# A change to a kernel

A Trainium2 kernel in raw Bass. Each change is traced through the code before it is run; then its result is given, and at the end why.

## The inputs

From the reference program:

~~~python
kernel_name = 'mk_xattn_seq_d2_seqx_r4_2b42ea'
~~~

The reference program's inputs, by name, type and shape:

~~~text
x: float32 [16, 256, 512]
ctx_2048: float32 [16, 256, 512]
mask_BxS2_bf1: bool [16, 256]
L0_xattn_ln1_w: float32 [512]
L0_xattn_ln1_b: float32 [512]
L0_xattn_ln2_w: float32 [512]
L0_xattn_ln2_b: float32 [512]
L0_xattn_maa_x: float32 [512]
L0_xattn_maa_w1: float32 [512, 160]
L0_xattn_maa_w2: float32 [5, 32, 512]
L0_xattn_maa_stack: float32 [5, 512]
L0_xattn_time_decay: float32 [512]
L0_xattn_decay_w1: float32 [512, 64]
L0_xattn_decay_w2: float32 [64, 512]
L0_xattn_faaaa: float32 [32, 16]
L0_xattn_Wr: float32 [512, 512]
L0_xattn_Wk: float32 [512, 512]
L0_xattn_Wv: float32 [512, 512]
L0_xattn_Wg: float32 [512, 512]
L0_xattn_Wo: float32 [512, 512]
L0_xattn_gn_w: float32 [512]
L0_xattn_gn_b: float32 [512]
L0_xattn_ffn_maa_k: float32 [512]
L0_xattn_ffn_maa_r: float32 [512]
L0_xattn_ffn_Wk: float32 [512, 512]
L0_xattn_ffn_Wr: float32 [512, 512]
L0_xattn_ffn_Wv: float32 [512, 512]
L1_xattn_ln1_w: float32 [512]
L1_xattn_ln1_b: float32 [512]
L1_xattn_q_w: float32 [512, 512]
L1_xattn_q_b: float32 [512]
L1_xattn_k_w: float32 [512, 512]
L1_xattn_k_b: float32 [512]
L1_xattn_v_w: float32 [512, 512]
L1_xattn_v_b: float32 [512]
L1_xattn_cproj_w: float32 [512, 512]
L1_xattn_cproj_b: float32 [512]
L1_xattn_ln2_w: float32 [512]
L1_xattn_ln2_b: float32 [512]
L1_xattn_fc_w: float32 [512, 2048]
L1_xattn_fc_b: float32 [2048]
L1_xattn_proj_w: float32 [2048, 512]
L1_xattn_proj_b: float32 [512]
~~~

## The kernel

This version passes the check below. Parts that the changes do not touch are left out, as marked.

~~~python
from contextlib import ExitStack
import concourse.bass as bass
from concourse import mybir
F32 = mybir.dt.float32
F32R = mybir.dt.float32r
U8 = mybir.dt.uint8
ALU = mybir.AluOpType
ACT = mybir.ActivationFunctionType
B, T, E = 16, 256, 512
EC = E // 128
TJ = T // 128
S = 16
MAA, NG, DEC = 32, 5, 64
AH, HD = 16, 32
INNER = 4 * E
FC = INNER // 128
EPS = 1e-5
SCALE = HD ** -0.5
# ... lines 19 to 29 left out
        self.sem, self.names, self.per = sem, names, len(names)
    def count(self, b, name):
        return b * self.per + self.names.index(name) + 1
def later(b):
    return not isinstance(b, int) or b > 0
def build(nc, x, prev1, prev2, s0, ctxt, mask, vec_a, w_a, maa1, maa2, maa2b, dec1, dec2,
          vec_b, vec_m, w_b, fc_b, rows_b, ident, blocks, sel_in, sel_out, scratch, scratch2, out):
    ctx = ExitStack()
    with ctx:
        def sem(name):
            return ctx.enter_context(nc.semaphore(name))
        def steps(name, names):
            return Steps(sem(name), names)
        def sb(c, name, shape, dt=F32):
            return c.enter_context(nc.sbuf_tensor(name, shape, dt))
        W = sb(ctx, "W", [128, 6, EC, E])
        idn = sb(ctx, "idn", [128, 128])
# ... lines 47 to 49 left out
        Wf = sb(ca, "Wf", [128, 2, EC, E])
# ... lines 51 to 53 left out
        m2 = sb(ca, "m2", [128, E])
        m2b = sb(ca, "m2b", [MAA, E])
        d1 = sb(ca, "d1", [128, EC, DEC])
        d2 = sb(ca, "d2", [DEC, E])
# ... lines 58 to 61 left out
        x_t = sb(ca, "x_t", [128, TJ, E])
# ... lines 63 to 92 left out
        x1 = sb(ca, "x1", [128, TJ, E])
# ... lines 94 to 98 left out
        xl = sb(ca, "xl", [128, TJ, E])
# ... lines 100 to 115 left out
        halves = ["a", "b"]
        cs = range(EC)
        X_PE = steps("X_PE", ["turn_a", "turn_b", "hid"] + [f"mix{g}{h}" for g in range(NG) for h in halves])
# ... lines 119 to 121 left out
        X_POOL = steps("X_POOL", ["eps", "rstd"] + [f"x5{g}{h}" for g in range(NG) for h in halves])
# ... lines 123 to 141 left out
        N_PE = steps("N_PE", [f"var{h}" for h in halves])
        N_ACT = steps("N_ACT", [f"sd{h}" for h in halves])
        N_DVE = steps("N_DVE", ["rstd", "norm", "affine", "gate"])
        K_PE = steps("K_PE", ["wo0", "wo1", "turn_a", "turn_b"] + [f"fk{h}" for h in halves]
                     + ["fr0", "fr1", "fv0", "fv1"])
        K_ACT = steps("K_ACT", [f"xn{c}" for c in cs] + [f"{n}{h}" for h in halves for n in ("relu", "kk")]
# ... lines 148 to 152 left out
        def sp_x(sp, b):
            if later(b):
                sp.wait_ge(X_DVE.sem, X_DVE.count(b - 1, "prev"))
            if later(b):
                sp.wait_ge(X_PE.sem, X_PE.count(b - 1, "turn_b"))
# ... lines 158 to 173 left out
        def x_pe1(pe, b):
            pe.wait_ge(X_DVE.sem, X_DVE.count(b, "norm"))
            for h in range(2):
# ... lines 177 to 182 left out
                for c in (2 * h, 2 * h + 1):
                    for j in range(TJ):
                        o = (c % 2) * T + j * 128
                        last = pe.transpose(XB[h][:, o:o + 128], x_t[:, j, c * 128:(c + 1) * 128], idn[:, :])
# ... lines 187 to 195 left out
        def x_pe2(pe, b, g):
            if g == 0:
                pe.wait_ge(X_ACT.sem, X_ACT.count(b, "h2"))
            for h in range(2):
                if g:
                    pe.wait_ge(X_DVE.sem, X_DVE.count(b, f"mix{g - 1}{2 * h + 1}"))
                for c in (2 * h, 2 * h + 1):
                    wt = m2[MAA * g:MAA * (g + 1), c * 128:(c + 1) * 128] if g < 4 else m2b[:, c * 128:(c + 1) * 128]
                    hid = h1[MAA * g:MAA * (g + 1), :] if g < 4 else h2[:, :]
                    last = pe.matmul(XB[h][:, (c % 2) * T:(c % 2 + 1) * T], wt, hid, start=True, stop=True)
                last.then_inc(X_PE.sem, 1)
        def x_act1(act, b):
# ... lines 208 to 211 left out
            for c in cs:
                act.wait_ge(X_PE.sem, X_PE.count(b, "turn_a" if c < 2 else "turn_b"))
                act.activation(xn[:, c, 1:T + 1], XB[c // 2][:, (c % 2) * T:(c % 2 + 1) * T], ACT.Identity,
                               bias=vcol("ln1_b", c), scale=vcol("ln1_w", c)).then_inc(X_ACT.sem, 1)
        def x_act_hid(act, b):
            if later(b):
                act.wait_ge(X_PE.sem, X_PE.count(b - 1, f"mix{NG - 1}b"))
            act.wait_ge(X_PE.sem, X_PE.count(b, "hid"))
# ... lines 220 to 235 left out
        def x_dve_norm(dve, b):
            dve.wait_ge(X_POOL.sem, X_POOL.count(b, "rstd"))
            dve.wait_ge(X_DVE.sem, X_DVE.count(b, "mean"))
            for j in range(TJ):
                last = dve.tensor_scalar(x_t[:, j, :], x_t[:, j, :], mv[:, j, 0:1], rstd[:, j:j + 1],
                                         ALU.subtract, ALU.mult)
            last.then_inc(X_DVE.sem, 1)
        def x_dve_shift(dve, b):
# ... lines 244 to 248 left out
            dve.tensor_tensor(sx[:, :, :], xn[:, :, 0:T], xn[:, :, 1:T + 1], ALU.subtract).then_inc(X_DVE.sem, 1)
        def x_dve_xx(dve, b):
# ... lines 251 to 253 left out
            for c in cs:
                dve.scalar_tensor_tensor(xx[:, c, :], sx[:, c, :], vcol("maa_x", c), xn[:, c, 1:T + 1],
                                         ALU.mult, ALU.add).then_inc(X_DVE.sem, 1)
        def x_dve2(dve, b, g):
# ... lines 258 to 263 left out
            for c in cs:
                if c % 2 == 0:
                    dve.wait_ge(X_PE.sem, X_PE.count(b, f"mix{g}{halves[c // 2]}"))
                dve.scalar_tensor_tensor(x5[:, g, c, :], XB[c // 2][:, (c % 2) * T:(c % 2 + 1) * T],
                                         va[:, VA.index("maa_k") + g, c:c + 1], sx[:, c, :],
                                         ALU.add, ALU.mult).then_inc(X_DVE.sem, 1)
        def x_pool1(pool, b):
# ... lines 271 to 276 left out
            pool.tensor_scalar(ve[:, :], mv[:, :, 1], 1.0, EPS, ALU.mult, ALU.add).then_inc(X_POOL.sem, 1)
# ... lines 278 to 284 left out
        def project(pe, bank, half, wt, g, c):
            for i in cs:
                last = pe.matmul(bank[:, half * T:(half + 1) * T], W[:, wt, i, c * 128:(c + 1) * 128],
# ... lines 288 to 310 left out
        def p_act(act, b, c):
# ... lines 312 to 326 left out
            act.activation(w_[:, c, :], ez[:, :], ACT.Exp, scale=-1.0).then_inc(P_ACT.sem, 1)
            act.activation(k_[:, c, :], PB[0][:, 0:T], ACT.Copy).then_inc(P_ACT.sem, 1)
        def p_act_vr(act, b, c):
            act.wait_ge(P_PE.sem, P_PE.count(b, f"vr{c}"))
            act.activation(v_[:, c, :], PB[1][:, 0:T], ACT.Copy).then_inc(P_ACT.sem, 1)
# ... lines 332 to 335 left out
            act.activation(vhi[:, c, :], PB[1][:, 0:T], ACT.Copy).then_inc(P_ACT.sem, 1)
            if later(b):
                act.wait_ge(S_POOL.sem, S_POOL.count(b - 1, f"rs{c}{S // 2 - 1}"))
            act.activation(r_[:, c, :], PB[1][:, T:2 * T], ACT.Copy).then_inc(P_ACT.sem, 1)
        def p_dve(dve, b, c):
# ... lines 341 to 343 left out
            dve.tensor_tensor(vlo[:, c, :], v_[:, c, :], vhi[:, c, :].bitcast(F32), ALU.subtract)\
# ... lines 345 to 349 left out
        def g_act(act, b, h):
# ... lines 351 to 355 left out
            act.wait_ge(G_PE.sem, G_PE.count(b, f"g{halves[h]}"))
            act.activation(th[:, :, :], PB[h][:, :].rearrange("p (c t) -> p c t", c=2), ACT.Tanh, scale=0.5)\
               .then_inc(G_ACT.sem, 1)
        def g_dve(dve, b, h):
# ... lines 360 to 362 left out
            dve.wait_ge(G_ACT.sem, G_ACT.count(b, f"th{halves[h]}"))
            dve.scalar_tensor_tensor(g2[:, 2 * h:2 * h + 2, :], th[:, :, :], 1.0,
                                     PB[h][:, :].rearrange("p (c t) -> p c t", c=2), ALU.add, ALU.mult)\
# ... lines 366 to 406 left out
        def s_dve(dve, b, c, e):
# ... lines 408 to 413 left out
            if e == BONUS:
# ... lines 415 to 419 left out
                dve.tensor_tensor(zv[:, :], value_bank(c, e)[:, 0:T], v_[:, c, :], ALU.mult).then_inc(S_DVE.sem, 1)
# ... lines 421 to 425 left out
            dve.tensor_tensor(kv[:, e % 2], value_bank(c, e)[:, :].rearrange("p (e t) -> p e t", e=2),
                              k_[:, c, :].unsqueeze(1).broadcast_to([128, 2, T]), ALU.mult)\
# ... lines 428 to 436 left out
            for n in range(2):
                d = 2 * e + n
                last = dve.tensor_tensor_scan(st[:, e % 2, n, 1:T + 1], w_[:, c, :], kv[:, e % 2, n, :],
                                              s0t[:, c, d:d + 1], ALU.mult, ALU.add)
            last.then_inc(S_DVE.sem, 1)
            if e == 1:
# ... lines 443 to 447 left out
                dve.scalar_tensor_tensor(ru[:, :], r_[:, c, :], vcol("bonus", c), k_[:, c, :], ALU.mult, ALU.mult)\
                   .then_inc(S_DVE.sem, 1)
        def s_pool(pool, b, c, q):
# ... lines 451 to 473 left out
            pool.tensor_tensor(rs[:, q % 2], st[:, q % 2, :, 0:T],
                               r_[:, c, :].unsqueeze(1).broadcast_to([128, 2, T]), ALU.mult)\
                .then_inc(S_POOL.sem, 1)
        def s_act(act, b, c, e):
# ... lines 478 to 485 left out
            act.activation(att[:, c, :], AB[:, 0:T], ACT.Copy).then_inc(S_ACT.sem, 1)
# ... lines 487 to 498 left out
        def n_act(act, b, h):
            act.wait_ge(N_PE.sem, N_PE.count(b, f"var{halves[h]}"))
            act.activation(sq[:, 2 * h:2 * h + 2, :], KB[:, :].rearrange("p (c t) -> p c t", c=2), ACT.Sqrt,
                           bias=small[:, 0:1]).then_inc(N_ACT.sem, 1)
        def n_dve(dve, b):
            dve.wait_ge(N_ACT.sem, N_ACT.count(b, "sdb"))
            dve.reciprocal(sq[:, :, :], sq[:, :, :]).then_inc(N_DVE.sem, 1)
            dve.wait_ge(N_DVE.sem, N_DVE.count(b, "rstd"))
            dve.tensor_tensor(att[:, :, :], att[:, :, :], sq[:, :, :], ALU.mult).then_inc(N_DVE.sem, 1)
            dve.wait_ge(N_DVE.sem, N_DVE.count(b, "norm"))
            for c in cs:
                last = dve.tensor_scalar(att[:, c, :], att[:, c, :], half_gn[:, 0, c:c + 1], half_gn[:, 1, c:c + 1],
                                         ALU.mult, ALU.add)
# ... lines 512 to 514 left out
            dve.tensor_tensor(att[:, :, :], att[:, :, :], g2[:, :, :], ALU.mult).then_inc(N_DVE.sem, 1)
# ... lines 516 to 525 left out
        def k_pe2(pe, b):
            pe.wait_ge(K_DVE.sem, K_DVE.count(b, "norm"))
            for h in range(2):
                if h:
                    pe.wait_ge(K_ACT.sem, K_ACT.count(b, "xn1"))
                for c in (2 * h, 2 * h + 1):
                    for j in range(TJ):
                        o = (c % 2) * T + j * 128
                        last = pe.transpose(KB[:, o:o + 128], xl[:, j, c * 128:(c + 1) * 128], idn[:, :])
# ... lines 535 to 563 left out
        def k_act1(act, b):
            if later(b):
                act.wait_ge(K_DVE.sem, K_DVE.count(b - 1, "xr"))
            for c in cs:
                act.wait_ge(K_PE.sem, K_PE.count(b, "turn_a" if c < 2 else "turn_b"))
                act.activation(xn2[:, c, 1:T + 1], KB[:, (c % 2) * T:(c % 2 + 1) * T], ACT.Identity,
                               bias=vcol("ln2_b", c), scale=vcol("ln2_w", c)).then_inc(K_ACT.sem, 1)
        def k_act_fk(act, b, h):
# ... lines 572 to 575 left out
            act.wait_ge(K_PE.sem, K_PE.count(b, f"fk{halves[h]}"))
            act.activation(kh, KB[:, :].rearrange("p (c t) -> p c t", c=2), ACT.Relu).then_inc(K_ACT.sem, 1)
            act.wait_ge(K_ACT.sem, K_ACT.count(b, f"relu{halves[h]}"))
            act.activation(kh, kh, ACT.Square).then_inc(K_ACT.sem, 1)
        def k_act_fr(act, b, j):
            act.wait_ge(K_PE.sem, K_PE.count(b, f"fr{j}"))
            act.activation(tr[:, j, :], KB[:, :], ACT.Tanh, scale=0.5).then_inc(K_ACT.sem, 1)
# ... lines 583 to 597 left out
        def k_dve_norm(dve, b):
            dve.wait_ge(K_DVE.sem, K_DVE.count(b, "mean"))
            dve.wait_ge(K_POOL.sem, K_POOL.count(b, "rstd"))
            for j in range(TJ):
                last = dve.tensor_scalar(xl[:, j, :], x1[:, j, :], mv2[:, j, 0:1], rstd2[:, j:j + 1],
                                         ALU.subtract, ALU.mult)
            last.then_inc(K_DVE.sem, 1)
        def k_dve2(dve, b):
# ... lines 606 to 608 left out
            dve.tensor_tensor(sx2, xn2[:, :, 0:T], xn2[:, :, 1:T + 1], ALU.subtract).then_inc(K_DVE.sem, 1)
# ... lines 610 to 614 left out
            for name, dst in (("ffn_maa_k", xk), ("ffn_maa_r", xr)):
                for c in cs:
                    last = dve.scalar_tensor_tensor(dst[:, c, :], sx2[:, c, :], vcol(name, c), xn2[:, c, 1:T + 1],
                                                    ALU.mult, ALU.add)
                last.then_inc(K_DVE.sem, 1)
        def k_dve_fv(dve, b, j):
            dve.wait_ge(K_ACT.sem, K_ACT.count(b, f"th{j}"))
            dve.wait_ge(K_PE.sem, K_PE.count(b, f"fv{j}"))
            dve.scalar_tensor_tensor(tr[:, j, :], tr[:, j, :], 1.0, KB[:, :], ALU.add, ALU.mult)\
               .then_inc(K_DVE.sem, 1)
            dve.wait_ge(K_DVE.sem, K_DVE.count(b, f"rv{j}"))
            dve.scalar_tensor_tensor(tr[:, j, :], tr[:, j, :], 0.5, x1[:, j, :], ALU.mult, ALU.add)\
               .then_inc(K_DVE.sem, 1)
        def k_pool(pool, b):
# ... lines 629 to 632 left out
            pool.tensor_scalar(ve2[:, :], mv2[:, :, 1], 1.0, EPS, ALU.mult, ALU.add).then_inc(K_POOL.sem, 1)
# ... lines 634 to 647 left out
        def round_a(eng, p, i, lag):
            def do(name, ahead, *more):
                b = i + ahead
                if name in p and (not isinstance(b, int) or 0 <= b < B):
                    p[name](eng, b, *more)
# ... lines 653 to 655 left out
            for slot in range(-1, len(elements) + lag):
                if 0 <= slot < len(elements):
                    do("S", 0, *elements[slot])
                for name, ahead, *more in SLOTS.get(slot - lag, ()):
                    do(name, ahead, *more)
            for name, ahead, *more in TAIL:
                do(name, ahead, *more)
        def phase_a(eng, p, lag=0):
            def do(name, b, *more):
                if name in p:
                    p[name](eng, b, *more)
# ... lines 667 to 684 left out
            round_a(eng, p, 0, lag)
            round_a(eng, p, 1, lag)
            with eng.Fori(2, B - 2) as i:
                round_a(eng, p, i, lag)
            round_a(eng, p, B - 2, lag)
            do("first_b", B - 1)
            round_a(eng, p, B - 1, lag)
            do("x1", B - 1)
            for name, *more in (("wo", 0), ("wo", 1), ("k_stat",), ("k_norm",), ("k_turn",), ("k_shift",),
                                ("fk", 0), ("fk", 1), ("fr", 0), ("fr", 1), ("fv", 0), ("fv", 1), ("save",)):
                do(name, B - 1, *more)
        a_done = [X_PE, X_ACT, X_DVE, X_POOL, P_PE, P_ACT, P_DVE, G_PE, G_ACT, G_DVE, S_PE, S_DVE, S_POOL,
                  S_ACT, N_PE, N_ACT, N_DVE, K_PE, K_ACT, K_DVE, K_POOL]
        def end_a(eng):
            for s in a_done:
                eng.wait_ge(s.sem, B * s.per)
            eng.wait_ge(saved, 16 * B)
        ca.close()
        cb = ctx.enter_context(ExitStack())
        WQH = sb(cb, "WQH", [128, 4, EC, E], F32R)
        WQL = sb(cb, "WQL", [128, 4, EC, E], F32R)
        vb = sb(cb, "vb", [128, len(VB), EC])
        rows = sb(cb, "rows", [128, 2, E])
        mhalf_b = sb(cb, "mhalf_b", [128, TJ])
        h_in = sb(cb, "h_in", [128, TJ, E])
        cx = sb(cb, "cx", [128, EC, T])
        cxh = sb(cb, "cxh", [128, EC, T], F32R)
        cxl = sb(cb, "cxl", [128, EC, T], F32R)
        mk8 = sb(cb, "mk8", [128, T], U8)
        mneg = sb(cb, "mneg", [128, T])
        bstat = sb(cb, "bstat", [128, TJ, 6])
        bmv = sb(cb, "bmv", [128, TJ, 2])
        bve = sb(cb, "bve", [128, TJ])
        brstd = sb(cb, "brstd", [128, TJ])
        hn = sb(cb, "hn", [128, EC, T])
        hnl = sb(cb, "hnl", [128, EC, T], F32R)
        hnh = sb(cb, "hnh", [128, EC, T], F32R)
# ... lines 722 to 735 stand in the diff
        hb = sb(cb, "hb", [128, TJ, E])
        b_in1 = sem("b_in1")
        m_in = sem("m_in")
        q_in = sem("q_in")
        hc_in = sem("hc_in")
        hb_in = sem("hb_in")
        hid_out = sem("hid_out")
        b_const = sem("b_const")
        split_hi = sem("split_hi")
        split_lo = sem("split_lo")
        hs = range(AH)
        L_PE = steps("L_PE", ["turn_a", "turn_b", "k_a", "q_a", "k_b", "q_b"])
        L_ACT = steps("L_ACT", ["cxh"] + [f"{n}{c}" for c in cs for n in ("hn", "hnh")]
                      + ["k0", "k1", "q0", "q1", "k2", "k3", "q2", "q3"])
        L_DVE = steps("L_DVE", ["stat", "mean", "norm", "cxl", "hnl", "mask"])
# ... lines 751 to 763 stand in the diff
        def bcol(name, c):
            return vb[:, VB.index(name), c:c + 1]
        def thirds(pe, dst, high, low, moving_high, moving_low, start, stop):
            pe.matmul(dst, high, moving_high, start=start, stop=False)
            pe.matmul(dst, high, moving_low, start=False, stop=False)
            return pe.matmul(dst, low, moving_high, start=False, stop=stop)
        def sp_hc(sp, b):
            if later(b):
                sp.wait_ge(L_DVE.sem, L_DVE.count(b - 1, "mask"))
            sp.dma_start(h_in[:, :, :], scratch[b].rearrange("(j p) e -> p j e", p=128)).then_inc(hc_in, 16)
            sp.dma_start(cx[:, :, :], ctxt[b].rearrange("(c p) t -> p c t", p=128)).then_inc(hc_in, 16)
            sp.dma_start(mk8[:, :], mask[b].partition_broadcast(128)).then_inc(hc_in, 16)
        def l_pe(pe, b):
# ... lines 777 to 784 stand in the diff
                        o = (c % 2) * T + j * 128
                        last = pe.transpose(LB[h][:, o:o + 128], h_in[:, j, c * 128:(c + 1) * 128], idn[:, :])
                last.then_inc(L_PE.sem, 1)
        def l_pe_qk(pe, b, slot, c):
            if c == 0:
                pe.wait_ge(L_ACT.sem, L_ACT.count(b, "hnh3"))
                pe.wait_ge(L_DVE.sem, L_DVE.count(b, ("hnl", "cxl")[slot]))
            elif c == 2:
                pe.wait_ge(L_ACT.sem, L_ACT.count(b, f"{'qk'[slot]}1"))
            for i in cs:
                wc = slice(c * 128, (c + 1) * 128)
                last = thirds(pe, LB[slot][:, (c % 2) * T:(c % 2 + 1) * T], WQH[:, slot, i, wc], WQL[:, slot, i, wc],
                              (hnh, cxh)[slot][:, i, :], (hnl, cxl)[slot][:, i, :], i == 0, i == EC - 1)
            if c % 2:
                last.then_inc(L_PE.sem, 1)
        def l_pe_v(pe, b, j, half):
            if half == 0:
                pe.wait_ge(L_ACT.sem, L_ACT.count(b, f"{'qk'[j]}3"))
            for c in (2 * half, 2 * half + 1):
                tok = slice(j * 128, (j + 1) * 128)
                last = thirds(pe, LB[j][:, :], cxh[:, c, tok], cxl[:, c, tok], WQH[:, 2, c, :], WQL[:, 2, c, :],
                              c == 0, c == EC - 1)
            if half:
                last.then_inc(V_PE.sem, 1)
        def l_act(act, b):
            act.wait_ge(hc_in, 48 * b + 48)
            if later(b):
                act.wait_ge(V_PE.sem, V_PE.count(b - 1, "v0"))
            act.activation(cxh[:, :, :], cx[:, :, :], ACT.Copy).then_inc(L_ACT.sem, 1)
        def l_act_turn(act, b):
# ... lines 815 to 818 left out
            for c in cs:
                act.wait_ge(L_PE.sem, L_PE.count(b, f"turn_{halves[c // 2]}"))
                for dst in (hn[:, c, :], hnh[:, c, :]):
                    act.activation(dst, LB[c // 2][:, (c % 2) * T:(c % 2 + 1) * T], ACT.Identity,
                                   bias=bcol("ln1_b", c), scale=bcol("ln1_w", c)).then_inc(L_ACT.sem, 1)
        def l_act_qk(act, b, slot, h):
            if later(b):
                act.wait_ge(A_PE.sem, A_PE.count(b - 1, f"s{8 * h + 7}"))
            act.wait_ge(L_PE.sem, L_PE.count(b, f"{'qk'[slot]}_{halves[h]}"))
            for n in (2 * h, 2 * h + 1):
                act.activation((qt, kt)[slot][:, n, :], LB[slot][:, (n % 2) * T:(n % 2 + 1) * T], ACT.Identity,
                               bias=bcol(("q_b", "k_b")[slot], n)).then_inc(L_ACT.sem, 1)
# ... lines 831 to 844 left out
        def l_dve_norm(dve, b):
            dve.wait_ge(L_DVE.sem, L_DVE.count(b, "mean"))
            dve.wait_ge(L_POOL.sem, L_POOL.count(b, "rstd"))
            for j in range(TJ):
                last = dve.tensor_scalar(h_in[:, j, :], h_in[:, j, :], bmv[:, j, 0:1], brstd[:, j:j + 1],
                                         ALU.subtract, ALU.mult)
            last.then_inc(L_DVE.sem, 1)
        def l_dve_low_cx(dve, b):
            if later(b):
                dve.wait_ge(V_PE.sem, V_PE.count(b - 1, "v0"))
            dve.wait_ge(L_ACT.sem, L_ACT.count(b, "cxh"))
            dve.tensor_tensor(cxl[:, :, :], cx[:, :, :], cxh[:, :, :].bitcast(F32), ALU.subtract)\
               .then_inc(L_DVE.sem, 1)
        def l_dve_low(dve, b):
# ... lines 859 to 861 left out
            dve.tensor_tensor(hnl[:, :, :], hn[:, :, :], hnh[:, :, :].bitcast(F32), ALU.subtract)\
               .then_inc(L_DVE.sem, 1)
        def l_dve_mask(dve, b):
            if later(b):
                dve.wait_ge(A_DVE.sem, A_DVE.count(b - 1, f"m{AH - 1}"))
            dve.tensor_scalar(mneg[:, :], mk8[:, :], 0.0, MASKED, ALU.is_equal, ALU.mult).then_inc(L_DVE.sem, 1)
        def l_dve_v(dve, b, j, half):
            if half == 0:
                return
            if j == 1:
                if later(b):
                    dve.wait_ge(A_PE.sem, A_PE.count(b - 1, f"o{AH - 1}"))
            dve.wait_ge(V_PE.sem, V_PE.count(b, f"v{j}"))
            dve.tensor_tensor(vt[:, j, :], LB[j][:, :], rows[:, 0, :], ALU.add).then_inc(V_DVE.sem, 1)
        def l_pool(pool, b):
# ... lines 877 to 880 left out
            pool.tensor_scalar(bve[:, :], bmv[:, :, 1], 1.0, EPS, ALU.mult, ALU.add).then_inc(L_POOL.sem, 1)
            pool.wait_ge(L_POOL.sem, L_POOL.count(b, "eps"))
            pool.tensor_tensor(brstd[:, :], bve[:, :], mhalf_b[:, :], ALU.pow).then_inc(L_POOL.sem, 1)
        def head(h):
            return h // 4, 32 * (h % 4)
        def a_pe(pe, b, h):
            if h == 0:
                pe.wait_ge(L_ACT.sem, L_ACT.count(b, "q1"))
            if h == AH // 2:
                pe.wait_ge(L_ACT.sem, L_ACT.count(b, "q1"))
            if h == AH // 2:
                pe.wait_ge(L_ACT.sem, L_ACT.count(b, f"q{EC - 1}"))
            if h < AH:
                c, p = head(h)
                if h >= 2:
                    pe.wait_ge(A_DVE.sem, A_DVE.count(b, f"m{h - 2}"))
                else:
                    if later(b):
                        pe.wait_ge(A_DVE.sem, A_DVE.count(b - 1, f"m{AH - 2 + h}"))
                for j in range(TJ):
# ... lines 901 to 930 stand in the diff
                dve.wait_ge(A_PE.sem, A_PE.count(b, f"s{h}"))
                if h >= NSC:
                    dve.wait_ge(A_ACT.sem, A_ACT.count(b, f"e{h - NSC}"))
                else:
                    if later(b):
                        dve.wait_ge(A_ACT.sem, A_ACT.count(b - 1, f"e{AH - 1}"))
                if h == 0:
                    dve.wait_ge(L_DVE.sem, L_DVE.count(b, "mask"))
                alone(dve, passed)
                for j in range(TJ):
                    last = dve.tensor_tensor_reduce(out=sc[:, h % NSC, j, :], in0=SB[h % 2][:, j * T:(j + 1) * T],
                                                    in1=mneg[:, :], scale=1.0, scalar=MASKED, op0=ALU.add, op1=ALU.max,
                                                    accum_out=mx[:, h % 2, j:j + 1])
                last.then_inc(A_DVE.sem, 1)
                dve.wait_ge(A_DVE.sem, A_DVE.count(b, f"m{h}"))
# ... lines 946 to 964 stand in the diff
                sp.wait_ge(hid_out, 16 * b)
            sp.dma_start(hb[:, :, :], scratch[b].rearrange("(j p) e -> p j e", p=128)).then_inc(hb_in, 16)
# ... lines 967 to 1013 stand in the diff
                return
            if j == 0:
# ... lines 1016 to 1043 stand in the diff
                b = i + ahead
                if name in p and (not isinstance(b, int) or 0 <= b < B):
# ... lines 1046 to 1053 stand in the diff
        def phase_b(eng, p, lag=0):
            def do(name, b, *more):
                if name in p:
                    p[name](eng, b, *more)
            for name, *more in (("hc",), ("L_stat",), ("L_norm",), ("L_cx",), ("L_turn",), ("L_low",), ("L_qk", 1, 0), ("L_qk", 1, 1),
                                ("E_qk", 1, 0), ("L_qk", 0, 0), ("L_qk", 0, 1), ("E_qk", 0, 0), ("L_qk", 1, 2),
                                ("L_qk", 1, 3), ("E_qk", 1, 1), ("L_qk", 0, 2), ("L_qk", 0, 3), ("E_qk", 0, 1), ("L_mask",)):
                do(name, 0, *more)
            round_b(eng, p, 0, lag)
            round_b(eng, p, 1, lag)
# ... lines 1064 to 1070 stand in the diff
        def end_b(eng):
            for s in b_done:
                eng.wait_ge(s.sem, B * s.per)
            eng.wait_ge(hid_out, 16 * B)
        cb.close()
        cc = ctx.enter_context(ExitStack())
        WMH = sb(cc, "WMH", [128, 8, EC, E], F32R)
        WML = sb(cc, "WML", [128, 8, EC, E], F32R)
        vm = sb(cc, "vm", [128, len(VM), EC])
        fcb = sb(cc, "fcb", [128, FC])
        pbias = sb(cc, "pbias", [128, E])
        mhalf_m = sb(cc, "mhalf_m", [128, TJ])
        hm = sb(cc, "hm", [128, TJ, E])
# ... lines 1084 to 1094 left out
        hp = sb(cc, "hp", [128, TJ, E])
# ... lines 1096 to 1105 left out
        M_PE = steps("M_PE", ["turn_a", "turn_b"])
# ... lines 1107 to 1120 left out
        def sp_hm(sp, b):
            if later(b):
                sp.wait_ge(M_PE.sem, M_PE.count(b - 1, "turn_b"))
# ... lines 1124 to 1138 left out
        def m_pool(pool, b):
# ... lines 1140 to 1143 left out
            pool.tensor_scalar(mve[:, :], mmv[:, :, 1], 1.0, EPS, ALU.mult, ALU.add).then_inc(M_POOL.sem, 1)
            pool.wait_ge(M_POOL.sem, M_POOL.count(b, "eps"))
            pool.tensor_tensor(mrstd[:, :], mve[:, :], mhalf_m[:, :], ALU.pow).then_inc(M_POOL.sem, 1)
        def m_dve_norm(dve, b):
            dve.wait_ge(M_DVE.sem, M_DVE.count(b, "mean"))
            dve.wait_ge(M_POOL.sem, M_POOL.count(b, "rstd"))
            for j in range(TJ):
                last = dve.tensor_scalar(hm[:, j, :], hm[:, j, :], mmv[:, j, 0:1], mrstd[:, j:j + 1],
                                         ALU.subtract, ALU.mult)
            last.then_inc(M_DVE.sem, 1)
        def m_pe(pe, b):
# ... lines 1155 to 1157 left out
            for h in range(2):
                for c in (2 * h, 2 * h + 1):
                    for j in range(TJ):
                        o = (c % 2) * T + j * 128
                        last = pe.transpose(MB[h][:, o:o + 128], hm[:, j, c * 128:(c + 1) * 128], idn[:, :])
                last.then_inc(M_PE.sem, 1)
        def m_act(act, b):
            if later(b):
                act.wait_ge(Y_DVE.sem, Y_DVE.count(b - 1, "low"))
            for c in cs:
                act.wait_ge(M_PE.sem, M_PE.count(b, f"turn_{halves[c // 2]}"))
                act.activation(y[:, c, :], MB[c // 2][:, (c % 2) * T:(c % 2 + 1) * T], ACT.Identity,
                               bias=vm[:, 1, c:c + 1], scale=vm[:, 0, c:c + 1]).then_inc(M_ACT.sem, 1)
        def y_act(act, b):
# ... lines 1172 to 1174 left out
            act.activation(yh[:, :, :], y[:, :, :], ACT.Copy).then_inc(Y_ACT.sem, 1)
        def y_dve(dve, b):
            dve.wait_ge(Y_ACT.sem, Y_ACT.count(b, "high"))
            dve.tensor_tensor(yl[:, :, :], y[:, :, :], yh[:, :, :].bitcast(F32), ALU.subtract).then_inc(Y_DVE.sem, 1)
        def f_pe(pe, b, c):
# ... lines 1180 to 1186 left out
            q, wc = c // 4, slice((c % 4) * 128, (c % 4 + 1) * 128)
# ... lines 1188 to 1200 left out
        def f_dve(dve, b, c):
# ... lines 1202 to 1209 left out
            dve.tensor_tensor(gll[:, c % RING, :], gl[:, c % 2, :], glh[:, c % RING, :].bitcast(F32), ALU.subtract)\
               .then_inc(F_DVE.sem, 1)
        def o_pe(pe, b, c):
# ... lines 1213 to 1216 left out
            for j in range(TJ):
                tok = slice(j * 128, (j + 1) * 128)
# ... lines 1219 to 1221 left out
        def o_pool(pool, b):
            pool.wait_ge(hp_in, 16 * b + 16)
            pool.tensor_tensor(hp[:, :, :], hp[:, :, :], pbias[:, :].unsqueeze(1).broadcast_to([128, TJ, E]), ALU.add)\
# ... lines 1225 to 1238 left out
        def round_c(eng, p, i):
            def do(name, ahead, *more):
                b = i + ahead
                if name in p and (not isinstance(b, int) or 0 <= b < B):
                    p[name](eng, b, *more)
# ... lines 1244 to 1253 left out
        def phase_c(eng, p):
# ... lines 1255 to 1258 left out
            with eng.Fori(1, B - 1) as i:
                round_c(eng, p, i)
            round_c(eng, p, B - 1)
# ... lines 1262 to 1264 left out
        loads_a += [(va[:, :, :], vec_a), (m1[:, :, :], maa1.rearrange("(c p) n -> p c n", p=128)), (m2[:, :], maa2),
                    (m2b[:, :], maa2b), (d1[:, :, :], dec1.rearrange("(c p) n -> p c n", p=128)), (d2[:, :], dec2),
                    (idn[:, :], ident), (blk[:, :, :], blocks), (seli32, sel_in), (selo[:, :, :], sel_out)]
# ... lines 1268 to 1271 left out
        def sp_first_b(sp, b):
            sp.wait_ge(G_PE.sem, G_PE.count(b, "gb"))
            for dst, src in loads_q:
                sp.dma_start(dst, src).then_inc(q_in, 16)
        @block.sync
        def _(sp):
            for dst, src in reversed(loads_a):
                sp.dma_start(dst, src).then_inc(weights_in, 16)
            phase_a(sp, {"x": sp_x, "s0": sp_s0, "x1": sp_x1, "save": sp_save, "first_b": sp_first_b})
            end_a(sp)
            for dst, src in loads_b:
                sp.dma_start(dst, src).then_inc(b_in1, 16)
            for n, (dst, src) in enumerate(loads_m[:6]):
                if n == 2:
                    sp.wait_ge(split_lo, len(QKVO))
                sp.dma_start(dst, src).then_inc(m_in, 16)
            phase_b(sp, {"hc": sp_hc, "hb": sp_hb, "hid": sp_hid})
            end_b(sp)
            for dst, src in loads_c:
                sp.dma_start(dst, src).then_inc(c_in, 16)
            sp.wait_ge(msplit_lo, 2)
            for dst, src in loads_m[6:]:
                sp.dma_start(dst, src).then_inc(m_in2, 16)
            phase_c(sp, {"hm": sp_hm, "hp": sp_hp, "out": sp_out})
            sp.wait_ge(stored, 16 * B)
        @block.scalar
        def _(act):
            act.wait_ge(weights_in, 16 * len(loads_a))
            act.wait_ge(const_ready, 4)
            phase_a(act, {"X_turn": x_act1, "X_hid": x_act_hid, "P_zk": p_act, "P_vr": p_act_vr, "G": g_act,
                          "S": s_act, "N": n_act, "k_turn": k_act1, "fk": k_act_fk, "fr": k_act_fr})
            end_a(act)
            act.wait_ge(q_in, 16 * len(loads_q))
# ... lines 1305 to 1311 stand in the diff
                if n == 6:
                    act.wait_ge(m_in2, 32)
                act.activation(WMH[:, n], W[:, RAW_AT[n]], ACT.Copy).then_inc(msplit_hi, 1)
            act.wait_ge(c_in, 16 * len(loads_c))
            phase_c(act, {"M_turn": m_act, "Y": y_act, "F": f_act})
        @block.vector
        def _(dve):
            dve.wait_ge(weights_in, 16 * len(loads_a))
            dve.tensor_scalar(half_gn[:, 0:1, :], va[:, VA.index("gn_w"):VA.index("gn_w") + 1, :], 0.5, None, ALU.mult)\
               .then_inc(const_ready, 1)
            dve.tensor_scalar(half_gn[:, 1:2, :], va[:, VA.index("gn_b"):VA.index("gn_b") + 1, :], 0.5, None, ALU.mult)\
               .then_inc(const_ready, 1)
            dve.tensor_copy(seli[:, :, :], seli32).then_inc(const_ready, 1)
            dve.memset(small[:, 0:1], EPS).then_inc(const_ready, 1)
            dve.wait_ge(const_ready, 4)
            phase_a(dve, {"X_stat": x_dve1, "X_norm": x_dve_norm, "X_shift": x_dve_shift, "X_xx": x_dve_xx,
                          "X_mix": x_dve2, "P_vr": p_dve, "G_out": g_dve, "S": s_dve, "N_out": n_dve,
                          "wo": k_dve_wo, "k_stat": k_dve_stat, "k_norm": k_dve_norm, "k_shift": k_dve2,
                          "fv": k_dve_fv}, LAG)
            end_a(dve)
            for n, w in enumerate(QKVO):
                dve.wait_ge(split_hi, n + 1)
# ... lines 1334 to 1340 stand in the diff
                dve.tensor_tensor(WML[:, n], W[:, RAW_AT[n]], WMH[:, n].bitcast(F32), ALU.subtract)\
                   .then_inc(msplit_lo, 1)
            phase_c(dve, {"M_stat": m_dve_stat, "M_norm": m_dve_norm, "Y": y_dve, "F": f_dve, "out": o_dve})
        @block.gpsimd
        def _(pool):
            pool.memset(mhalf[:, :], -0.5).then_inc(b_const, 1)
            pool.wait_ge(b_const, 1)
            pool.wait_ge(weights_in, 16 * len(loads_a))
            phase_a(pool, {"X_stat": x_pool1, "X_mix": x_pool2, "S": s_pool, "k_stat": k_pool}, LAG)
            end_a(pool)
            pool.memset(mhalf_b[:, :], -0.5).then_inc(b_const, 1)
            pool.wait_ge(b_const, 2)
            pool.wait_ge(b_in1, 16 * len(loads_b))
            phase_b(pool, {"L_stat": l_pool, "C_hb": c_pool})
            end_b(pool)
            pool.memset(mhalf_m[:, :], -0.5).then_inc(b_const, 1)
            pool.wait_ge(b_const, 3)
            pool.wait_ge(c_in, 16 * len(loads_c))
            phase_c(pool, {"M_stat": m_pool, "hp": o_pool})
        @block.tensor
        def _(pe):
            pe.wait_ge(weights_in, 16 * len(loads_a))
            pe.wait_ge(const_ready, 4)
            phase_a(pe, {"X_turn": x_pe1, "X_hid": x_pe_hid, "X_mix": x_pe2, "P_zk": p_pe, "P_vr": p_pe_vr,
                         "G": g_pe, "S": s_pe, "S_begin": s_pe_begin, "N": n_pe, "wo": k_pe_wo, "k_turn": k_pe2,
# ... lines 1366 to 1372 stand in the diff
            phase_c(pe, {"M_turn": m_pe, "F": f_pe, "O": o_pe})
def kernel(**inputs):
    import numpy as np
    import concourse.bacc as bacc
    from concourse.bass_utils import run_bass_kernel_spmd
    a = {k: np.asarray(v) for k, v in inputs.items()}
    def l0(n):
        return a["L0_xattn_" + n]
    def l1(n):
        return a["L1_xattn_" + n]
    def cols(vectors):
        return np.ascontiguousarray(np.stack([v.reshape(EC, 128).T for v in vectors], axis=1))
# ... lines 1385 to 1390 left out
    arrays = {
        "x": a["x"],
        "prev1": np.ascontiguousarray(ctx_[:, 1, :].reshape(B, EC, 128).transpose(0, 2, 1)),
        "prev2": np.ascontiguousarray(ctx_[:, 0, :].reshape(B, EC, 128).transpose(0, 2, 1)),
        "s0": np.ascontiguousarray(ctx_[:, 2:2 + S, :].reshape(B, EC, 128, S).transpose(0, 2, 1, 3).reshape(B, 128, EC * S)),
        "ctxt": np.ascontiguousarray(ctx_.transpose(0, 2, 1)),
        "mask": a["mask_BxS2_bf1"].view(np.uint8),
        "vec_a": cols([l0("ln1_w"), l0("ln1_b"), l0("maa_x"), *l0("maa_stack"), l0("time_decay"),
                       l0("faaaa").reshape(E), l0("gn_w"), l0("gn_b"), l0("ln2_w"), l0("ln2_b"),
# ... lines 1400 to 1402 left out
        "maa2": np.ascontiguousarray(l0("maa_w2")[:4].reshape(4 * MAA, E)),
# ... lines 1404 to 1408 left out
        "w_b": np.stack([l1("q_w"), l1("k_w"), l1("v_w"), l1("cproj_w")]
                        + [np.ascontiguousarray(l1("fc_w")[:, n * E:(n + 1) * E]) for n in range(4)]
                        + [l1("proj_w")[n * E:(n + 1) * E] for n in range(4)]),
# ... lines 1412 to 1422 left out
    scratch = nc.dram_tensor("scratch", (B, T, E), F32, kind="Internal").ap()
    scratch2 = nc.dram_tensor("scratch2", (B, T, E), F32, kind="Internal").ap()
    out = nc.dram_tensor("out_0", (B, T, E), F32, kind="ExternalOutput").ap()
# ... lines 1426 to 1428 left out
~~~

## The check

Each version is built for the chip and then run in the instruction-level simulator with its race detector on. The run must end, and the outputs must be finite and agree with the reference within bounds. A version can fail by a data race, a semaphore race, a deadlock, NaN or inf, wrong values, a read of memory that it has not written, or a refusal by the build. The simulator fills memory that was never written with NaN and refuses most reads of bytes that still belong to an earlier tile.

## Change 1, to the kernel above

~~~diff
--- before.py
+++ after.py
@@ -722,14 +722,13 @@
         qt = sb(cb, "qt", [128, EC, T])
         kt = sb(cb, "kt", [128, EC, T])
         vt = sb(cb, "vt", [128, TJ, E])
-        NSC = 3
+        NSC = 4
         sc = sb(cb, "sc", [128, NSC, TJ, T])
         pt = sb(cb, "pt", [128, 2, 2, T])
         mx = sb(cb, "mx", [128, 2, TJ])
         nmx = sb(cb, "nmx", [128, 2, TJ])
-        den = sb(cb, "den", [128, TJ, AH])
-        rden = sb(cb, "rden", [128, TJ, AH])
-        ao = sb(cb, "ao", [128, TJ, E])
+        den = sb(cb, "den", [128, 2, TJ])
+        rden = sb(cb, "rden", [128, 2, TJ])
         aot = sb(cb, "aot", [128, EC, T])
         aol = sb(cb, "aol", [128, EC, T], F32R)
         aoh = sb(cb, "aoh", [128, EC, T], F32R)
@@ -751,13 +750,16 @@
         V_PE = steps("V_PE", ["v1", "v0"])
         V_DVE = steps("V_DVE", ["v1", "v0"])
         L_POOL = steps("L_POOL", ["eps", "rstd"])
-        A_PE = steps("A_PE", [n for h in range(AH + 3) for n in ([f"s{h}"] if h < AH else [])
-                              + ([f"t{h - 2}"] if 2 <= h < AH + 2 else []) + ([f"o{h - 3}"] if h >= 3 else [])])
+        TURN, OUT = 3, 4
+        A_SLOTS = range(AH + OUT)
+        A_PE = steps("A_PE", [n for h in A_SLOTS for n in ([f"s{h}"] if h < AH else [])
+                              + ([f"t{h - TURN}"] if 0 <= h - TURN < AH else []) + ([f"o{h - OUT}"] if h >= OUT else [])])
         A_ACT = steps("A_ACT", [f"e{h}" for h in hs])
-        A_DVE = steps("A_DVE", [n for h in range(AH + 2) for n in ([f"m{h}", f"n{h}"] if h < AH else [])
-                                + ([f"p{h - 2}"] if h >= 2 else [])])
-        C_PE = steps("C_PE", ["turn_a", "turn_b", "c0", "c1"])
-        C_DVE = steps("C_DVE", ["rden", "ao", "aotl", "hid0", "hid1"])
+        A_DVE = steps("A_DVE", [n for h in A_SLOTS for n in ([f"m{h}", f"n{h}"] if h < AH else [])
+                                + ([f"r{h - 1}", f"w{h - 1}"] if 1 <= h <= AH else [])
+                                + ([f"p{h - TURN}"] if 0 <= h - TURN < AH else [])])
+        C_PE = steps("C_PE", ["c0", "c1"])
+        C_DVE = steps("C_DVE", ["aol_a", "aol_b", "hid0", "hid1"])
         C_ACT = steps("C_ACT", [f"{n}_{h}" for h in halves for n in ("aot", "aoh")])
         C_POOL = steps("C_POOL", ["hb"])
         LB, SB, TBK, OB, CB = banks[0:2], banks[2:4], banks[4], banks[5:7], banks[7]
@@ -777,8 +779,6 @@
             pe.wait_ge(L_DVE.sem, L_DVE.count(b, "norm"))
             if later(b):
                 pe.wait_ge(V_DVE.sem, V_DVE.count(b - 1, "v0"))
-            if not isinstance(b, int) or b > 1:
-                pe.wait_ge(C_ACT.sem, C_ACT.count(b - 2, "aoh_b"))
             for h in range(2):
                 for c in (2 * h, 2 * h + 1):
                     for j in range(TJ):
@@ -901,30 +901,26 @@
                     last = pe.matmul(SB[h % 2][:, j * T:(j + 1) * T], qt[p:p + HD, c, j * 128:(j + 1) * 128],
                                      kt[p:p + HD, c, :], start=True, stop=True)
                 last.then_inc(A_PE.sem, 1)
-            if 2 <= h < AH + 2:
-                n = h - 2
-                pe.wait_ge(A_ACT.sem, A_ACT.count(b, f"e{n}"))
-                if n:
-                    pe.wait_ge(A_DVE.sem, A_DVE.count(b, f"p{n - 1}"))
-                else:
-                    if later(b):
-                        pe.wait_ge(A_DVE.sem, A_DVE.count(b - 1, f"p{AH - 1}"))
+            if 0 <= h - TURN < AH:
+                n = h - TURN
+                pe.wait_ge(A_DVE.sem, A_DVE.count(b, f"p{n - 1}" if n else "w0"))
                 for i in range(2):
                     for j in range(TJ):
                         o = i * T + j * 128
                         last = pe.transpose(TBK[:, o:o + 128], sc[:, n % NSC, j, i * 128:(i + 1) * 128], idn[:, :])
                 last.then_inc(A_PE.sem, 1)
-            if h >= 3:
-                g = h - 3
-                pe.wait_ge(A_DVE.sem, A_DVE.count(b, f"p{g}"))
-                if g == 0:
+            if h >= OUT:
+                n = h - OUT
+                c, p = head(n)
+                pe.wait_ge(A_DVE.sem, A_DVE.count(b, f"p{n}"))
+                if n == 0:
                     pe.wait_ge(V_DVE.sem, V_DVE.count(b, "v0"))
+                if n % (AH // 2) == 0:
                     if later(b):
-                        pe.wait_ge(C_DVE.sem, C_DVE.count(b - 1, "ao"))
-                for j in range(TJ):
-                    for i in range(2):
-                        last = pe.matmul(OB[j][:, g * HD:(g + 1) * HD], pt[:, g % 2, i, j * 128:(j + 1) * 128],
-                                         vt[:, i, g * HD:(g + 1) * HD], start=(i == 0), stop=(i == 1))
+                        pe.wait_ge(C_ACT.sem, C_ACT.count(b - 1, f"aoh_{halves[c // 2]}"))
+                for i in range(2):
+                    last = pe.matmul(OB[c // 2][p:p + HD, (c % 2) * T:(c % 2 + 1) * T], vt[:, i, n * HD:(n + 1) * HD],
+                                     pt[:, n % 2, i, :], start=(i == 0), stop=(i == 1))
                 last.then_inc(A_PE.sem, 1)
         def a_dve(dve, b, h):
             if h < AH:
@@ -946,19 +942,25 @@
                 if h >= 2:
                     dve.wait_ge(A_ACT.sem, A_ACT.count(b, f"e{h - 2}"))
                 dve.tensor_scalar(nmx[:, h % 2, :], mx[:, h % 2, :], -SCALE, None, ALU.mult).then_inc(A_DVE.sem, 1)
-            if 2 <= h < AH + 2:
-                n = h - 2
+            if 1 <= h <= AH:
+                n = h - 1
+                dve.wait_ge(A_ACT.sem, A_ACT.count(b, f"e{n}"))
+                dve.reciprocal(rden[:, n % 2, :], den[:, n % 2, :]).then_inc(A_DVE.sem, 1)
+                dve.wait_ge(A_DVE.sem, A_DVE.count(b, f"r{n}"))
+                for j in range(TJ):
+                    last = dve.tensor_scalar(sc[:, n % NSC, j, :], sc[:, n % NSC, j, :], rden[:, n % 2, j:j + 1], None,
+                                             ALU.mult)
+                last.then_inc(A_DVE.sem, 1)
+            if 0 <= h - TURN < AH:
+                n = h - TURN
                 dve.wait_ge(A_PE.sem, A_PE.count(b, f"t{n}"))
                 dve.tensor_copy(pt[:, n % 2], TBK[:, :].rearrange("p (i t) -> p i t", i=2)).then_inc(A_DVE.sem, 1)
         def a_act(act, b, h):
-            if h == 0:
-                if later(b):
-                    act.wait_ge(C_DVE.sem, C_DVE.count(b - 1, "rden"))
             if h < AH:
                 act.wait_ge(A_DVE.sem, A_DVE.count(b, f"n{h}"))
                 for j in range(TJ):
                     last = act.activation(sc[:, h % NSC, j, :], sc[:, h % NSC, j, :], ACT.Exp, bias=nmx[:, h % 2, j:j + 1],
-                                          scale=SCALE, accum_out=den[:, j, h:h + 1])
+                                          scale=SCALE, accum_out=den[:, h % 2, j:j + 1])
                 last.then_inc(A_ACT.sem, 1)
         def sp_hb(sp, b):
             if later(b):
@@ -967,47 +969,24 @@
         def sp_hid(sp, b):
             sp.wait_ge(C_DVE.sem, C_DVE.count(b, "hid1"))
             sp.dma_start(scratch2[b].rearrange("(j p) e -> p j e", p=128), hb[:, :, :]).then_inc(hid_out, 16)
-        def c_pe_turn(pe, b):
-            pe.wait_ge(C_DVE.sem, C_DVE.count(b, "ao"))
-            pe.wait_ge(V_DVE.sem, V_DVE.count(b if isinstance(b, int) and b == B - 1 else b + 1, "v0"))
-            for h in range(2):
-                for c in (2 * h, 2 * h + 1):
-                    for j in range(TJ):
-                        o = (c % 2) * T + j * 128
-                        last = pe.transpose(LB[h][:, o:o + 128], ao[:, j, c * 128:(c + 1) * 128], idn[:, :])
-                last.then_inc(C_PE.sem, 1)
         def c_pe_out(pe, b, j, half):
             if half == 0:
                 if j:
                     pe.wait_ge(C_DVE.sem, C_DVE.count(b, "hid0"))
                 else:
-                    pe.wait_ge(C_DVE.sem, C_DVE.count(b, "aotl"))
-                    pe.wait_ge(C_ACT.sem, C_ACT.count(b, "aoh_b"))
+                    pe.wait_ge(C_DVE.sem, C_DVE.count(b, "aol_b"))
             for c in (2 * half, 2 * half + 1):
                 tok = slice(j * 128, (j + 1) * 128)
                 last = thirds(pe, CB[:, :], aoh[:, c, tok], aol[:, c, tok], WQH[:, 3, c, :], WQL[:, 3, c, :],
                               c == 0, c == EC - 1)
             if half:
                 last.then_inc(C_PE.sem, 1)
-        def c_dve_ao(dve, b):
-            dve.wait_ge(A_ACT.sem, A_ACT.count(b, f"e{AH - 1}"))
-            if later(b):
-                dve.wait_ge(C_DVE.sem, C_DVE.count(b - 1, "ao"))
-            dve.reciprocal(rden[:, :, :], den[:, :, :]).then_inc(C_DVE.sem, 1)
-            dve.wait_ge(C_DVE.sem, C_DVE.count(b, "rden"))
-            dve.wait_ge(A_PE.sem, A_PE.count(b, f"o{AH - 1}"))
-            if later(b):
-                dve.wait_ge(C_PE.sem, C_PE.count(b - 1, "turn_b"))
-            for j in range(TJ):
-                last = dve.tensor_tensor(ao[:, j, :].rearrange("p (h d) -> p h d", h=AH),
-                                         OB[j][:, :].rearrange("p (h d) -> p h d", h=AH),
-                                         rden[:, j, :].unsqueeze(2).broadcast_to([128, AH, HD]), ALU.mult)
-            last.then_inc(C_DVE.sem, 1)
-        def c_dve_low(dve, b):
+        def c_dve_low(dve, b, h):
             if later(b):
                 dve.wait_ge(C_PE.sem, C_PE.count(b - 1, "c1"))
-            dve.wait_ge(C_ACT.sem, C_ACT.count(b, "aoh_b"))
-            dve.tensor_tensor(aol[:, :, :], aot[:, :, :], aoh[:, :, :].bitcast(F32), ALU.subtract)\
+            dve.wait_ge(C_ACT.sem, C_ACT.count(b, f"aoh_{halves[h]}"))
+            half = slice(2 * h, 2 * h + 2)
+            dve.tensor_tensor(aol[:, half, :], aot[:, half, :], aoh[:, half, :].bitcast(F32), ALU.subtract)\
                .then_inc(C_DVE.sem, 1)
         def c_dve_hid(dve, b, j, half):
             if half == 0:
@@ -1016,28 +995,26 @@
                 dve.wait_ge(C_POOL.sem, C_POOL.count(b, "hb"))
             dve.wait_ge(C_PE.sem, C_PE.count(b, f"c{j}"))
             dve.tensor_tensor(hb[:, j, :], CB[:, :], hb[:, j, :], ALU.add).then_inc(C_DVE.sem, 1)
-        def c_act(act, b):
-            if later(b):
-                act.wait_ge(C_DVE.sem, C_DVE.count(b - 1, "aotl"))
+        def c_act(act, b, h):
+            if later(b):
+                act.wait_ge(C_DVE.sem, C_DVE.count(b - 1, "aol_b"))
             if later(b):
                 act.wait_ge(C_PE.sem, C_PE.count(b - 1, "c1"))
-            for h in range(2):
-                act.wait_ge(C_PE.sem, C_PE.count(b, f"turn_{halves[h]}"))
-                for dst in (aot[:, 2 * h:2 * h + 2, :], aoh[:, 2 * h:2 * h + 2, :]):
-                    act.activation(dst, LB[h][:, :].rearrange("p (c t) -> p c t", c=2), ACT.Copy).then_inc(C_ACT.sem, 1)
+            act.wait_ge(A_PE.sem, A_PE.count(b, f"o{AH // 2 * (h + 1) - 1}"))
+            for dst in (aot[:, 2 * h:2 * h + 2, :], aoh[:, 2 * h:2 * h + 2, :]):
+                act.activation(dst, OB[h][:, :].rearrange("p (c t) -> p c t", c=2), ACT.Copy).then_inc(C_ACT.sem, 1)
         def c_pool(pool, b):
             pool.wait_ge(hb_in, 16 * b + 16)
             pool.tensor_tensor(hb[:, :, :], hb[:, :, :], rows[:, 1, :].unsqueeze(1).broadcast_to([128, TJ, E]), ALU.add)\
                 .then_inc(C_POOL.sem, 1)
         B_SLOTS = {
-            0: [("L_v", 0, 1, 0), ("L_v", 0, 1, 1), ("C_ao", -1), ("C_hb", -1), ("L_stat", 1)], 1: [("L_v", 0, 0, 0)],
-            2: [("L_v", 0, 0, 1)], 3: [("L_norm", 1), ("L_cx", 1)], 4: [("C_turn", -1)], 5: [("C_low", -1)], 6: [("L_turn", 1)],
-            7: [("C_out", -1, 0, 0), ("L_low", 1)], 8: [("C_out", -1, 0, 1)],
-            9: [("L_qk", 1, 1, 0)], 10: [("L_qk", 1, 1, 1), ("E_qk", 1, 1, 0)],
-            11: [("C_out", -1, 1, 0)], 12: [("C_out", -1, 1, 1), ("hid", -1)],
-            13: [("L_qk", 1, 0, 0)], 14: [("L_qk", 1, 0, 1), ("E_qk", 1, 0, 0)],
-            15: [("L_qk", 1, 1, 2)], 16: [("L_qk", 1, 1, 3), ("E_qk", 1, 1, 1), ("L_mask", 1)],
-            17: [("L_qk", 1, 0, 2)], 18: [("L_qk", 1, 0, 3), ("E_qk", 1, 0, 1)],
+            0: [("L_v", 0, 1, 0), ("L_v", 0, 1, 1), ("C_low", -1, 1), ("C_hb", -1), ("L_stat", 1)], 1: [("L_v", 0, 0, 0)],
+            2: [("L_v", 0, 0, 1)], 3: [("L_norm", 1)], 4: [("C_out", -1, 0, 0), ("L_cx", 1)], 5: [("L_turn", 1)],
+            6: [("C_out", -1, 0, 1), ("L_low", 1)], 8: [("L_qk", 1, 1, 0)], 9: [("L_qk", 1, 1, 1), ("E_qk", 1, 1, 0)],
+            10: [("C_out", -1, 1, 0)], 11: [("C_out", -1, 1, 1), ("hid", -1)],
+            12: [("L_qk", 1, 0, 0)], 13: [("L_qk", 1, 0, 1), ("E_qk", 1, 0, 0)], 14: [("C_ao", 0, 0)], 15: [("C_low", 0, 0)],
+            16: [("L_qk", 1, 1, 2)], 17: [("L_qk", 1, 1, 3), ("E_qk", 1, 1, 1), ("L_mask", 1)],
+            18: [("L_qk", 1, 0, 2)], 19: [("L_qk", 1, 0, 3), ("C_ao", 0, 1), ("E_qk", 1, 0, 1)],
         }
         def round_b(eng, p, i, lag):
             def do(name, ahead, *more):
@@ -1046,8 +1023,8 @@
                     p[name](eng, b, *more)
             do("hc", 1)
             do("hb", -1)
-            for slot in range(AH + 3 + lag):
-                if slot < AH + 3:
+            for slot in range(AH + OUT + lag):
+                if slot < AH + OUT:
                     do("A", 0, slot)
                 for name, ahead, *more in B_SLOTS.get(slot - lag, ()):
                     do(name, ahead, *more)
@@ -1064,7 +1041,7 @@
             with eng.Fori(2, B - 1) as i:
                 round_b(eng, p, i, lag)
             round_b(eng, p, B - 1, lag)
-            for name, *more in (("hb",), ("C_ao",), ("C_hb",), ("C_turn",), ("C_low",), ("C_out", 0, 0), ("C_out", 0, 1),
+            for name, *more in (("hb",), ("C_low", 1), ("C_hb",), ("C_out", 0, 0), ("C_out", 0, 1),
                                 ("C_out", 1, 0), ("C_out", 1, 1), ("hid",)):
                 do(name, B - 1, *more)
         b_done = [V_PE, V_DVE, L_PE, L_ACT, L_DVE, L_POOL, A_PE, A_ACT, A_DVE, C_PE, C_DVE, C_ACT, C_POOL]
@@ -1305,7 +1282,7 @@
             for n in QKVO:
                 act.activation(WQH[:, n], W[:, n], ACT.Copy).then_inc(split_hi, 1)
             act.wait_ge(b_in1, 16 * len(loads_b))
-            phase_b(act, {"L_cx": l_act, "L_turn": l_act_turn, "E_qk": l_act_qk, "A": a_act, "C_turn": c_act})
+            phase_b(act, {"L_cx": l_act, "L_turn": l_act_turn, "E_qk": l_act_qk, "A": a_act, "C_ao": c_act})
             end_b(act)
             act.wait_ge(m_in, 16 * 6)
             for n in range(8):
@@ -1334,7 +1311,7 @@
                 dve.tensor_tensor(WQL[:, w], W[:, w], WQH[:, w].bitcast(F32), ALU.subtract).then_inc(split_lo, 1)
             dve.wait_ge(b_in1, 16 * len(loads_b))
             phase_b(dve, {"L_stat": l_dve, "L_norm": l_dve_norm, "L_cx": l_dve_low_cx, "L_low": l_dve_low, "L_mask": l_dve_mask, "L_v": l_dve_v,
-                          "A": a_dve, "C_ao": c_dve_ao, "C_low": c_dve_low, "C_out": c_dve_hid}, 1)
+                          "A": a_dve, "C_low": c_dve_low, "C_out": c_dve_hid}, 1)
             end_b(dve)
             for n in range(8):
                 dve.wait_ge(msplit_hi, n + 1)
@@ -1366,7 +1343,7 @@
                          "fk": k_pe_fk, "fr": k_pe_fr, "fv": k_pe_fv})
             end_a(pe)
             pe.wait_ge(split_lo, len(QKVO))
-            phase_b(pe, {"L_turn": l_pe, "L_qk": l_pe_qk, "L_v": l_pe_v, "A": a_pe, "C_turn": c_pe_turn,
+            phase_b(pe, {"L_turn": l_pe, "L_qk": l_pe_qk, "L_v": l_pe_v, "A": a_pe,
                          "C_out": c_pe_out})
             end_b(pe)
             pe.wait_ge(msplit_lo, 8)
~~~

### Trace

1. The diff, hunk by hunk.
 - Buffers: `NSC` 3→4, `den`/`rden` become `[128, 2, TJ]`, and `ao` is gone.
 - Step lists: `TURN, OUT = 3, 4`. A_PE, A_DVE (new `r`, `w`), C_PE (`c0`, `c1`) and C_DVE (`aol_a`, `aol_b`, `hid0`, `hid1`) change.
 - `l_pe`: the wait on `C_ACT aoh_b` of b-2 is removed (banks LB).
 - `a_pe`: transposes run at slot n+3 into TBK. Output matmuls run at slot n+4 into `OB[c // 2][p:p+HD, ...]`, with `vt` stationary.
 - `a_dve`: adds a reciprocal and an in-place scale of `sc`; the copy to `pt` moves to slot n+3.
 - `a_act`: the `rden` wait is removed; the sum goes to `den[:, h % 2, j:j + 1]`.
 - C: `c_pe_turn` and `c_dve_ao` are removed; `c_dve_low` and `c_act` work by half, and `c_act` reads OB.
 - `B_SLOTS`, `round_b`, the tail and the phase_b dictionaries follow.

2. Space. `sc` grows by TJ*T*4 = 2048 bytes per partition, `ao` gives back TJ*E*4 = 4096, and `den` and `rden` shrink from 128 to 16 bytes each. The phase is smaller.

3. Step lists against issue order.
 - A_PE: slots 0..19, with s for h<16, t for h=3..18 and o for h=4..19, so 48 names. `a_pe` issues s, t, o in that order.
 - A_DVE: m, n, then r{h-1}, w{h-1} for h=1..16, then p{h-3} for h=3..18, so 80 names. `a_dve` issues them in that order.
 - C_ACT is `aot_a, aoh_a, aot_b, aoh_b`. `("C_ao", 0, 0)` at 14 and `("C_ao", 0, 1)` at 19 emit exactly that.
 - C_DVE: `C_low 0` comes at slot 15 of round b. In round b+1, `C_low 1` is at 0, hid0 at 6 and hid1 at 11, all before `C_low 0` of b+1 at 15. This agrees with the list.
 - C_PE: c0 at 6, c1 at 11. `end_b` waits B*per, and the totals match because the tail issues `C_low` 1, four `C_out` and `hid` for B-1.

4. L lists after the move. L_PE: turn at 5, k_a at 9, q_a at 13, k_b at 17, q_b at 19. L_ACT: cxh at 4, hn/hnh at 5, then k, q, k, q at 9, 13, 17, 19. L_DVE: stat/mean 0, norm 3, cxl 4, hnl 6, mask 17. All are in list order.

5. `sc` ring. m{h} overwrites slot h%4 and waits only for `e{h - NSC}`. Can the transpose of head h-4 still be reading? At h=4, `a_dve(3)` waited for `t0` before p0, and m4 follows in DVE order. At h=9, `a_dve(8)` waited for t5. Across rounds, m0..m3 follow p15 of b-1, issued at slot 18 after waiting for t15. The ring of 4 is covered.

6. Is the scaled `sc` ready for the transpose? t{n} waits `p{n - 1}` or `w0`. For n=1, p0 is issued at slot 3 after w2, so its count covers w1. For n=15, p14 comes at slot 17 and w15 at slot 16. For n=0 the wait is w0 itself. The removed e{n} wait is carried by `dve.wait_ge(A_ACT.sem, ... f"e{n}")` before r{n}. VectorE is strict FIFO per the Trainium skill's PSUM page, and the count itself includes the w increment.

7. TBK. t{n} overwrites what p{n-1} read, and the wait names p{n-1}. t0 of b waits w0(b), whose count lies above p15(b-1). Closed.

8. `den` and `rden`. e{h} writes `den[h % 2]`, read by r{h-2}. e{h} waits n{h}, issued at slot h, after r{h-2} at slot h-1. e0 of b waits n0(b), after r15(b-1) at slot 16. The removed `rden` wait is thus replaced. r{n} writes `rden[n % 2]`, last read by w{n-2}; the DVE wait on r{n-1} has a count past w{n-2}. The read-after-write r{n}→w{n} has its own `dve.wait_ge(A_DVE.sem, ... f"r{n}")`; the Trainium skill's Vector engine page reports a pointer scalar read stale with no semaphore between two such consecutive instructions.

9. `pt`. p{n} overwrites `pt[n % 2]`, read by o{n-2}. p{n} waits t{n} (PE slot n+3), while o{n-2} is at slot n+2, so the A_PE count of t{n} includes it. o{n} waits p{n}. Across rounds, t0(b) and t1(b) count past o15(b-1).

10. Arithmetic of the output. TBK column i*T + j*128 holds keys i on partitions and queries j along columns, so `pt[:, n % 2, i, :]` is [128 keys, 256 queries]. `vt[:, i, n*HD:...]` is [128 keys, 32]. The product is [32, 256] on partitions p..p+31. Head 5: c=1, p=32, `OB[0][32:64, 256:512]`; embedding index 5*32 = 160 = 128+32. Head 15: c=3, p=96, `OB[1][96:128, 256:512]`. `aot[:, 2h:2h+2, :]` from `OB[h]` gives chunk c and row p+d, as `c_pe_out` expects. Dividing each query row before the transpose equals the former division after the product.

11. Operand legality and written bits. M=32 with output starts 0/32/64/96 are the column tiles the TensorE page allows, and 256 columns fit the bank. Does `start` of head 4 (OB[0], partitions 0-31) harm head 0? It clears bits of that bank × quadrant, not data, and head 0's pair i=0,1 is already complete. No two groups are open together. All OB writes use all 128 rows, so no row-tile collision arises.

12. OB between PE and ScalarE. `c_act(b,0)` waits o7, then reads OB[0] while PE writes only OB[1]. o0(b+1) waits `aoh_a` of b; o8(b+1) has c=2 and waits `aoh_b` of b. `c_act(b,1)` waits o15. There is no collision in either bank.

13. LB without the removed wait. C no longer touches LB. `l_pe` still waits V_DVE v0 of b-1, the last DVE reader of both banks (v1 precedes v0). The first k projection waits hnh3, V waits `q3`/`k3`.

14. `aot`, `aoh`, `aol`, CB. `c_act` waits `aol_b` and `c1` of b-1, covering the DVE and PE readers of all halves. `c_dve_low` waits c1(b-1) before `aol`. `c_pe_out` waits `aol_b`(b), which follows DVE's wait on `aoh_b` and counts past `aol_a` and hid1(b-1), so CB is free too.

15. `vt`. o0 waits `v0` (DVE slot 3, since lag is 1; PE needs it at slot 4). The rewrite of `vt` waits o15 of b-1.

16. Deadlock, middle round.
 - PE slot 4: `C_out` of b-1 needs `aol_b`, DVE slot 1, which needs `aoh_b`(b-1) from ACT slot 19 of the prior round. That needs o15, issued in PE slot 19 before `L_qk`.
 - PE 5 turn needs norm, DVE slot 4. ACT 4 needs V_PE v0, PE slot 2. DVE 5 cxl needs ACT 4.
 - PE 10 needs hid0, DVE slot 7, needing c0 from PE 6 and the Pool add, whose load SP issued at the round's start.
 - ACT 14 needs o7 (PE 11) and c1(b-1) (PE 11). DVE 16 needs ACT 14. PE 16 needs k1, ACT 9.
 - Inner chain: DVE slot h waits e{h-1}, ACT waits n{h}, PE t at h waits p{h-4} from DVE h-1.
 Every edge listed here points to an earlier slot or stays in the same one.

17. Ends. In round 0, `C_low` and `C_out` with b=-1 are skipped. DVE runs 21 slots, so entry 19 is reached. In round 15 the ahead-1 entries are skipped and both `C_ao` run. In the tail SP issues `hb` first. `alone` and the left-out waits of `l_act_turn` are not visible.

18. Weighing. No fault was met. The riskiest new access is the transpose of `sc[n % NSC]` right after its in-place scaling, closed by `A_DVE.count(b, f"p{n - 1}" if n else "w0")`. The overwrite four heads later is closed by the `t{n}` wait in the DVE slot before. The forecast is a pass; the remaining risk lies in unseen builder rules for the 32-column fp32 output at partition 96.

Verdict before the run: it passes the check (chance of passing: 88 in 100).

### Result

The version passed the check.

## Why change 1 passed

A near version failed with a data race:

~~~text
PsumBankConflict: PSUM bank conflict (core 0): DVE READ(bank4) and the earlier PE WRITE(bank4) both use PSUM bank 4, partitions 0-31, and nothing orders them: the earlier instruction is PE instruction #5906 and engine DVE is only synchronized with PE instructions through #5900.
Prior Instruction I-10453 :  PE Matmult out=[dt.float32@bank4_set+384:[[512, 128], [1, 128]]] in=[dt.float32@idn_set:[[128, 128], [1, 128]], dt.float32@sc_set+896:[[2048, 128], [1, 128]]] start_tensor_calc=True stop_tensor_calc=True is_transpose=True tile_size=(128, 128) tile_position=(0, 0)  update:S[A_PE]++1
[cut]
~~~

From that version to this one:

~~~diff
--- before.py
+++ after.py
@@ -904,5 +904,5 @@
             if 0 <= h - TURN < AH:
                 n = h - TURN
-                pe.wait_ge(A_DVE.sem, A_DVE.count(b, f"w{n}"))
+                pe.wait_ge(A_DVE.sem, A_DVE.count(b, f"p{n - 1}" if n else "w0"))
                 for i in range(2):
                     for j in range(TJ):
~~~

The break could most easily come at bank 4, `TBK`, a single bank that each head's four transposes fill and `dve.tensor_copy(pt[:, n % 2], TBK...)` empties. The deciding line is `pe.wait_ge(A_DVE.sem, A_DVE.count(b, f"p{n - 1}" if n else "w0"))`. `p{n - 1}` is the copy that empties the bank. Its count also covers `w{n}`: `p{n - 1}` and `w{n + 1}` both belong to DVE slot n+2, `w{n}` to slot n+1. For n=15, `p14` is at slot 17 and `w15` at 16. `w0` stands after `p15` of the round before.

The near version waited for `w{n}`, one DVE slot before `p{n - 1}`. That orders the scaled `sc` but not the copy, so PE may refill bank 4 first. The message shows it: the PE write at bank4+384 is the i=1, j=1 transpose, and `sc_set+896` is 512+256+128, so n % 4 is 1. The DVE read is likely the copy of the head before; the message does not print that instruction. DVE is synchronized only through PE #5900, not #5906. The rule, from the message and the Trainium skill's PSUM page, is that two engines on one bank and quadrant must be ordered.

On a chip. No chip run of this version is shown, and a pass in the simulator leaves that open.

The trace in hindsight. The forecast was right. Step 7 decided it, naming the bank 4 reuse and the wait on `p{n-1}`; step 6 showed that this wait also covers the scaling. Step 5 is false where it says m{h} "waits only for `e{h - NSC}`": the same branch has `dve.wait_ge(A_PE.sem, A_PE.count(b, f"s{h}"))`, and `s{h}` in PE slot h counts past `t{h-4}` in slot h-1, so that wait alone guards the ring. Its conclusion stands. Step 18's doubt about the 32-column output at partition 96 is settled for the build and simulator. Step 17 leaves `alone` and part of `l_act_turn` unseen.

To carry over. When a producer step is put between softmax and a transpose into one shared PSUM bank, check that the transpose's wait covers both the new input and the copy that last emptied the bank, by counting both names in the engine's step list.
